# A change to a kernel

A Trainium2 kernel in raw Bass. Each change is traced through the code before it is run; then its result is given, and at the end why.

## The inputs

From the reference program:

~~~python
kernel_name = 'mk_conv_seq_d2_conv_nhwc512_r4_3c9ce2'
~~~

The reference program's inputs, by name, type and shape:

~~~text
x: float32 [4, 32, 32, 128]
L0_conv_attn_mask: float32 [16, 64, 64]
L0_conv_norm1_g: float32 [128]
L0_conv_norm1_b: float32 [128]
L0_conv_qkv_w: float32 [384, 128]
L0_conv_qkv_b: float32 [384]
L0_conv_proj_w: float32 [128, 128]
L0_conv_proj_b: float32 [128]
L0_conv_norm2_g: float32 [128]
L0_conv_norm2_b: float32 [128]
L0_conv_fc1_w: float32 [1024, 128]
L0_conv_fc1_b: float32 [1024]
L0_conv_fc2_w: float32 [128, 512]
L0_conv_fc2_b: float32 [128]
L1_conv_Wq: float32 [128, 16]
L1_conv_bq: float32 [16]
L1_conv_Wk: float32 [128, 16]
L1_conv_bk: float32 [16]
L1_conv_Wv: float32 [128, 128]
L1_conv_bv: float32 [128]
L1_conv_gamma: float32 [1]
~~~

## The kernel

This version passes the check below. Parts that the changes do not touch are left out, as marked.

~~~python
from contextlib import ExitStack
import concourse.bass as bass
import numpy as np
from concourse import mybir
F32 = mybir.dt.float32
F16 = mybir.dt.float16
BF16 = mybir.dt.bfloat16
ALU = mybir.AluOpType
ACT = mybir.ActivationFunctionType
AX = mybir.AxisListType
B, H, W, DIM = 4, 32, 32, 128
WIN, SHIFT = 8, 4
# ... lines 13 to 16 left out
PAIRS = WPAIRS * B
TOK = B * H * W
# ... lines 19 to 26 left out
BT = NB // 128
# ... lines 28 to 30 left out
VSCALE = 16.0
# ... lines 32 to 37 left out
def build(nc, t):
    ctx = ExitStack()
    with ctx:
        def sb(name, shape, dt=F32):
            return ctx.enter_context(nc.sbuf_tensor(name, shape, dt))
        def sem(name):
            return ctx.enter_context(nc.semaphore(name))
# ... lines 45 to 76 left out
        x_all = sb("x_all", [128, PAIRS, DIM])
# ... lines 78 to 140 left out
        x2_shifted = sem("x2_shifted")
# ... lines 142 to 172 left out
        def wait(eng, s, value):
            if not isinstance(value, int) or value > 0:
                eng.wait_ge(s, value)
# ... lines 176 to 213 left out
        def mlp_pool(pool):
            def rstd_of(c, u):
                pool.wait_ge(l2_stats, c * 2 + 2)
                wait(pool, l2_norm, c - 1)
                pool.tensor_tensor(veps2[:, u, :], mv2[:, u, :, 1], ln_const[:, 1, :], ALU.add).then_inc(l2_pool, 1)
# ... lines 219 to 229 left out
            def residual(c, u):
                pool.wait_ge(rest_loaded, REST_LOADS)
                wait(pool, x1_ready, c - 1)
                pool.tensor_tensor(xb[:, u], x_all[:, at(c * TPC, TPC)],
                                   proj_b[:].unsqueeze(1).broadcast_to([128, TPC, DIM]), ALU.add).then_inc(xb_ready, 1)
# ... lines 235 to 238 left out
            def shift(c):
                pool.wait_ge(x2_turned, c + 1)
                pool.wait_ge(pads_set, PADS + 2)
                rows = x_all[:, c * TPC:c * TPC + TPC]
                pool.tensor_tensor(rows, rows, gbv[:].unsqueeze(1).broadcast_to([128, TPC, DIM]), ALU.add)\
                    .then_inc(x2_shifted, 1)
# ... lines 245 to 281 left out
            def pads():
                for k, (rows, value) in enumerate(((mh[:], 0.0), (mconst[:], 0.0), (mconst[0:2], 1.0),
# ... lines 284 to 290 left out
        def mlp_pe(pe):
            def fc1(b, v, k):
                if k == 0:
                    pe.wait_ge(l2_ready, b + 1)
                for block_, bank, done, used in ((HBLK + k, GATE_BANK[k % 2], gate_done, silu_done),
                                                 (k, UP_BANK[k % 2], up_done, h_done)):
                    wait(pe, used, b * HBLK + k - 1)
                    for n, (ws, ys) in enumerate(((0, 0), (1, 0), (0, 1))):
# ... lines 299 to 301 left out
            def fc2(b, k):
# ... lines 303 to 310 left out
                for tile in range(TPC):
# ... lines 312 to 315 left out
                    else:
                        for n, (ws, h) in enumerate(((0, hh), (1, hh), (0, hl))):
# ... lines 318 to 321 left out
            def project(c, u):
                pe.wait_ge(at_ready, c + 1)
                wait(pe, x1_ready, c)
                for k in range(TPC):
                    for n, (xs, ws) in enumerate(((0, 0), (0, 1), (1, 0))):
# ... lines 327 to 335 left out
            def turn_a(c, u):
                out = ps[:, at_bank(c), :].bitcast(F16).rearrange("p (t s q) -> p t s q", t=TPC, s=2)
                for s, src in enumerate((ah, al)):
# ... lines 339 to 345 left out
            def turn_x2(c):
                pe.wait_ge(x2_ready, c + 1)
                for k in range(TPC):
                    last = pe.transpose(ps[:, OUT_BANK, 128 * k:128 * k + 128], x_all[:, c * TPC + k, :], ident[:])
# ... lines 350 to 441 left out
        def mlp_dve(dve):
            def hidden(b, k):
# ... lines 444 to 446 left out
                dve.scalar_tensor_tensor(out=hid[:, k, :], in0=ps[:, UP_BANK[k % 2], :],
                                         scalar=fc1_bias[:, k:k + 1], in1=sg[:, k % 2, :], op0=ALU.add,
                                         op1=ALU.mult).then_inc(h_done, 1)
            def residual_sum(c, u):
# ... lines 451 to 453 left out
                dve.scalar_tensor_tensor(out=x1[:, u].rearrange("p t q -> p (t q)"), in0=ps[:, PRJ_BANK, :],
                                         scalar=1.0 / WSCALE, in1=xb[:, u].rearrange("p t q -> p (t q)"),
                                         op0=ALU.mult, op1=ALU.add).then_inc(x1_ready, 1)
# ... lines 457 to 461 left out
            def total(c, u):
                dve.wait_ge(h_used, c * HBLK + HBLK)
                dve.scalar_tensor_tensor(out=x_all[:, c * TPC:c * TPC + TPC].rearrange("p t q -> p (t q)"),
                                         in0=ps[:, OUT_BANK, :], scalar=1.0 / (WSCALE * WSCALE),
                                         in1=x1[:, u].rearrange("p t q -> p (t q)"), op0=ALU.mult,
                                         op1=ALU.add).then_inc(x2_ready, 1)
# ... lines 468 to 473 left out
            def normalise(c, u):
                dve.wait_ge(l2_rstd, c + 1)
                wait(dve, l2_turned, c - 1)
                for k in range(TPC):
                    last = dve.tensor_scalar(yn[:, u, 128 * k:128 * k + 128], x1[:, u, k, :],
                                             rstd2[:, u, k:k + 1], nmr2[:, u, k:k + 1], ALU.mult, ALU.add)
# ... lines 480 to 490 left out
            def first_maxima():
# ... lines 492 to 498 left out
                for side in range(0, 128, 64):
                    last = dve.scalar_tensor_tensor(out=mh[:, 0, :, side + 1], in0=mh[:, 0, :, side], scalar=-MSCALE,
                                                    in1=mx[:, 0:BT], op0=ALU.mult, op1=ALU.add)
# ... lines 502 to 562 left out
            def bias():
                dve.wait_ge(rest_loaded, REST_LOADS)
                dve.wait_ge(fc1_b_sum, 1)
                dve.tensor_tensor(fc1_bias[:], ps[:, at_bank(0), 0:2 * HBLK], fc1_b[:], ALU.add)\
# ... lines 567 to 571 left out
        def mlp_act(act):
            def gate(b, k):
                act.wait_ge(gate_done, b * HBLK + k + 1)
                wait(act, h_done, b * HBLK + k - 1)
                act.activation(sg[:, k % 2, :], ps[:, GATE_BANK[k % 2], :], ACT.Silu,
                               bias=fc1_bias[:, HBLK + k:HBLK + k + 1], scale=1.0 / WSCALE).then_inc(silu_done, 1)
            def high_of_h(b, k):
                act.wait_ge(h_done, b * HBLK + k + 1)
                wait(act, h_used, b * HBLK)
                act.activation(hh[:, k, :], hid[:, k, :], ACT.Copy).then_inc(hh_done, 1)
            def high_of_a(c, u):
# ... lines 583 to 585 left out
                act.activation(ah[:, u].rearrange("p t d -> p (t d)"),
                               a_all[:, at(c * TPC, TPC)].rearrange("p t e h d -> p (t e h d)"), ACT.Copy)\
                    .then_inc(a_hi, 1)
            def high_of_y(c, u):
                act.wait_ge(l2_turned, c + 1)
                act.activation(y_t[:, u, 0, :], ps[:, YT_BANK, :], ACT.Copy).then_inc(l2_hi, 1)
# ... lines 592 to 630 left out
            def early(left):
                if left == 5:
                    act.wait_ge(fc1_w_scaled, 1)
                    act.activation(fc1_w16[:, 0, :], w_scaled[:], ACT.Copy).then_inc(fc1_w_hi, 1)
                if left == 2:
                    high_of_y(0, 0)
                if left == 1:
                    act.wait_ge(fc1_b_ready, 2)
                    act.activation(warm2[:], fc1_bias[:, 0:1], ACT.Silu)
                    act.activation(fc2_ws[:].rearrange("p k d -> p (k d)"), fc2_w[:].rearrange("p k d -> p (k d)"),
                                   ACT.Copy, scale=WSCALE).then_inc(fc2_w_scaled, 1)
                    act.wait_ge(fc2_w_scaled, 1)
                    act.activation(fc2_w16[:, 0].rearrange("p k d -> p (k d)"),
                                   fc2_ws[:, 0:SPLIT].rearrange("p k d -> p (k d)"), ACT.Copy).then_inc(fc2_w_hi, 1)
# ... lines 645 to 649 left out
            def weights():
                act.wait_ge(rest_loaded, REST_LOADS)
                act.wait_ge(qkv_w_lo, 1)
                act.activation(w_scaled[:], fc1_w[:], ACT.Identity, bias=0.0, scale=gains[:, 2:3])\
                    .then_inc(fc1_w_scaled, 1)
            return body, early, at_first, weights, turned_x2
        with ExitStack() as st:
# ... lines 657 to 712 left out
            def _(sp):
                for c in range(CHUNKS):
                    sp.dma_start(x_all[:, TPC * c:TPC * c + TPC, :],
                                 t["x"][:, TPC * c:TPC * c + TPC, :]).then_inc(x_loaded[c], 16)
                    if c == 2:
                        sp.wait_ge(qkv_loaded, 32)
                        sp.wait_ge(turn_loaded, 16)
                        sp.dma_start(mask_f[:], t["mask"]).then_inc(mask_loaded, 16)
                for dst, name in REST:
                    sp.dma_start(dst[:], t[name]).then_inc(rest_loaded, 16)
                sp.wait_ge(keys_set, 1)
                def body(n, it, w):
                    r = w % BUFS
                    if valid(n, -1):
                        sp.wait_ge(qt_ready, n + 2)
                        if at_step(n, 1):
                            sp.wait_ge(keys_set, 2)
                        for j in range(2 if at_step(n, -1) else 4):
                            rows = slice(ROWS * j, ROWS * j + ROWS)
                            sp.dma_start(k_t[rows, (r + 1) % BUFS, j], qk_t[rows, (r + 1) % 2, 1]).then_inc(kz_ready[(r + 1) % 2], 16)
                steps(sp, body, nothing)
            def pe_pairs(pe):
# ... lines 735 to 752 left out
                def project(out, i, cols):
                    for n, (xs, ws) in enumerate(((0, 0), (0, 1), (1, 0))):
# ... lines 755 to 788 left out
                def body(n, it, w, parts):
# ... lines 790 to 825 left out
                    if valid(n, 3):
                        wait(pe, plo_done, n - 2)
                        wait(pe, norm_done, n - 3)
                        for hp in range(HP):
                            out = pv_ps[:, hp].rearrange("p e r d -> p (e r d)")
                            for k, (p, vals) in enumerate(((p_hi, v_hi), (p_hi, v_lo), (p_lo, v_hi))):
# ... lines 832 to 851 left out
            def _(dve):
# ... lines 853 to 856 left out
                def ln_stats_of(c):
                    dve.wait_ge(x_loaded[c], 16)
                    for k in range(TPC):
                        last = dve.bn_stats(stats[:, c, k, :], x_all[:, TPC * c + k, :])
# ... lines 861 to 865 left out
                def ln_norm_of(c):
                    dve.wait_ge(ln_rstd, c + 1)
                    wait(dve, ln_turned, c - 3)
                    for k in range(TPC):
                        last = dve.tensor_scalar(xn[:, c % 4, 128 * k:128 * k + 128], x_all[:, TPC * c + k, :],
                                                 rstd[:, c, k:k + 1], nmr[:, c, k:k + 1], ALU.mult, ALU.add)
# ... lines 872 to 884 left out
                dve.tensor_tensor(b_sum[:], ps[0:33, S_BANK, 0:3 * DIM], qkv_b[:], ALU.add).then_inc(qkv_b_ready, 1)
# ... lines 886 to 957 left out
            def _(act):
# ... lines 959 to 966 left out
                def copy(out, in_):
                    return act.activation(out, in_, ACT.Copy)
# ... lines 969 to 972 left out
                def ln_norm_of(c, tiles=range(TPC)):
                    act.wait_ge(ln_rstd, c + 1)
                    wait(act, ln_turned, c - 3)
                    for k in tiles:
                        last = act.activation(xn[:, c % 4, 128 * k:128 * k + 128], x_all[:, TPC * c + k, :],
                                              ACT.Identity, bias=nmr[:, c, k:k + 1], scale=rstd[:, c, k:k + 1])
# ... lines 979 to 985 left out
                act.activation(w_scaled[:, 0:3 * DIM], qkv_w[:], ACT.Identity, bias=0.0, scale=gains[:, 0:1])\
# ... lines 987 to 993 left out
                def body(n, it, w):
# ... lines 995 to 1015 left out
                    if at_step(n, 0):
                        ln_norm_of(3)
                        act.wait_ge(attn_loaded, 16 * len(ATTN))
                        act.activation(proj_ws[:], proj_w[:], ACT.Copy, scale=WSCALE).then_inc(proj_w_scaled, 1)
# ... lines 1020 to 1049 left out
            def _(pool):
                for k, (part, value) in enumerate(((v_hi[:], 0.0), (v_lo[:], 0.0),
# ... lines 1052 to 1059 left out
                def ln_rstd_of(c):
                    pool.wait_ge(ln_stats, 2 * c + 2)
                    pool.tensor_tensor(veps[:, c, :], mv[:, c, :, 1], ln_const[:, 1, :], ALU.add).then_inc(ln_pool, 1)
# ... lines 1063 to 1069 left out
                pool.wait_ge(qkv_w_hi, 1)
                pool.tensor_tensor(qkv_w16[:, 1, :], w_scaled[:, 0:3 * DIM], qkv_w16[:, 0, :], ALU.subtract)\
                    .then_inc(qkv_w_lo, 1)
                pool.wait_ge(rows_set, 3)
                def body(n, it, w):
                    r = w % BUFS
                    u = r % 2
                    k = (r + 2) % BUFS
                    if valid(n, -2):
                        pool.wait_ge(rope_done, n + 3)
                        wait(pool, lo_done, n + 2)
                        pool.tensor_tensor(
                            rot[:, u].rearrange("p a h (s d) -> p (a h) s d", s=2),
                            ta[:, u].rearrange("p a h (s d) -> p (a h) s d", s=2),
                            tb[:, u].rearrange("p a h (s d) -> p (a h) s d", s=2)[:, :, ::-1, :], ALU.add)\
                            .then_inc(r_done, 1)
                    if valid(n, 2):
                        pool.wait_ge(phi_done, n - 1)
                        pool.tensor_tensor(p_lo[:, u], e_buf[:, u], p_hi[:, u], ALU.subtract).then_inc(plo_done, 1)
                    if valid(n, -2):
                        pool.wait_ge(hi_done, n + 3)
                        pool.tensor_tensor(q_rows[:, k, :, 16:24], rot[:, u, 0], q_rows[:, k, :, 0:8], ALU.subtract)
                        pool.memset(q_rows[:, k, :, MAXROW:MAXROW + 2], 0.0)
                        pool.tensor_tensor(k_rows[:, u, :, 8:16], rot[:, u, 1], k_rows[:, u, :, 0:8], ALU.subtract)\
                            .then_inc(lo_done, 1)
                    if at_step(n, -1):
                        ln_rstd_of(2)
                        pool.memset(k_t[:, 2:BUFS].bitcast(F32), 0.0).then_inc(keys_set, 1)
                        ln_rstd_of(3)
                        pool.wait_ge(mask_known, 1)
                        with pool.If(pool.value_load(mask_any[0:1, 0:1].bitcast(mybir.dt.int32)) > 0):
                            pool.wait_ge(mask_hi, 1)
                            pool.tensor_tensor(mrest[:].rearrange("p s w k -> p (s w k)"),
                                               mask_f[:].rearrange("p s w k -> p (s w k)"),
                                               mask16[:, 0].rearrange("p s w k -> p (s w k)"), ALU.subtract)\
                                .then_inc(mask_mid, 1)
                            pool.wait_ge(mask_mid, 1)
                            pool.tensor_copy(mask16[:, 1].rearrange("p s w k -> p (s w k)"),
                                             mrest[:].rearrange("p s w k -> p (s w k)")).then_inc(mask_mid, 1)
                            pool.wait_ge(mask_mid, 2)
                            pool.tensor_tensor(mask16[:, 2].rearrange("p s w k -> p (s w k)"),
                                               mrest[:].rearrange("p s w k -> p (s w k)"),
                                               mask16[:, 1].rearrange("p s w k -> p (s w k)"), ALU.subtract)\
                                .then_inc(mask_lo, 1)
                    if isinstance(n, int) and 0 <= n < 4:
                        ln_rstd_of(4 + n)
                    if at_step(n, 1):
                        pool.wait_ge(proj_w_hi, 1)
                        pool.tensor_tensor(proj_w16[:, 1, :], proj_ws[:], proj_w16[:, 0, :], ALU.subtract)\
                            .then_inc(proj_w_lo, 1)
                steps(pool, body, mlp_pool(pool)[1])
        until_mlp.close()
        x2_all = sb("x2_all", [128, TOK])
        sg = sb("sg", [128, 2, CHUNK])
        hid = sb("hid", [128, HBLK, CHUNK])
        hh = sb("hh", [128, SPLIT, CHUNK], F16)
        hl = sb("hl", [128, SPLIT, CHUNK], F16)
        mh = sb("mh", [128, 2, BT, 128], F16)
        mconst = sb("mconst", [128, 128], F16)
        val = sb("val", [128, 2, 2, BT, DIM + 4], F16)
        fg_done = sem("fg_done")
        fg_hi = sem("fg_hi")
        fg_ready = sem("fg_ready")
        y_ready = [sem(f"y_ready{k}") for k in range(3)]
        v4_done = sem("v4_done")
        v4_hi = sem("v4_hi")
        v4_ready = sem("v4_ready")
        s4_done = sem("s4_done")
        max4_done = sem("max4_done")
        mh_hi = sem("mh_hi")
        mh_ready = sem("mh_ready")
        mt_done = sem("mt_done")
        mrow_ready = sem("mrow_ready")
        st4_done = sem("st4_done")
        exp4_done = sem("exp4_done")
        eh_done = sem("eh_done")
        el_done = sem("el_done")
        el_last = sem("el_last")
        pvb_done = sem("pvb_done")
        pv4_done = sem("pv4_done")
# ... lines 1150 to 1155 stand in the diff
        E_BUFS, H_BUFS, LAG, AHEAD = 3, 4, 2, 9
        TILES = B * BT
        PADS = 8
        gbv = sb("gbv", [128, DIM])
        warm4 = sb("warm4", [128, 1])
        fg_bm = sb("fg_bm", [128, 1])
        fgh = sb("fgh", [128, 2, 512], F16)
        xr = sb("xr", [128, 3, NB], F16)
        yr = sb("yr", [128, 3, NB], F16)
        mrows = sb("mrows", [128, 2, NB], F16)
        mx = sb("mx4", [128, TILES])
        mxh = sb("mxh", [128, BT, 2])
        e4 = sb("e4", [128, E_BUFS, NB])
# ... lines 1169 to 1174 stand in the diff
        def two(bank):
            return ps[:, bank:bank + 2, :].rearrange("p a b -> p (a b)")
        def blocks(j):
            return range(3 * j, min(3 * j + 3, BT))
        def fg_count(b, h):
            return 2 * b + h + 1
        def fg_bank(b, h):
            return ((FIRST_BANK, FIRST_BANK), (PRJ_BANK, YT_BANK))[b][h] if b < 2 else AUX
        def v_bank(b, h):
            return (PRJ_BANK, YT_BANK)[h] if b == 0 else AUX
        def tokens(b, first, count):
            return x2_all[:, b * NB + first:b * NB + first + count]
        def project_fg(pe, b, h):
            pe.matmul(ps[:, fg_bank(b, h), :], fg_w[:], tokens(b, 512 * h, 512), start=True, stop=True)\
                .then_inc(fg_done, 1)
        def four_tiles(pe, b, h, bank, right):
            for k in range(4):
                last = pe.matmul(ps[:, bank, 128 * k:128 * k + 128], tokens(b, 512 * h + 128 * k, 128), right,
                                 start=(k == 0), stop=True, skip_group_check=True)
            return last
        def project_v(pe, b, h):
            four_tiles(pe, b, h, v_bank(b, h), wv[:]).then_inc(v4_done, 1)
        def turn_maxima(pe, b, bank):
            pe.wait_ge(mh_ready, b * BT + BT)
            out = ps[:, bank, :].bitcast(F16)
            for n in range(BT):
                last = pe.transpose(out[:, 128 * n:128 * n + 128], mh[:, b % 2, n, :], ident16[:])
            last.then_inc(mt_done, 1)
        def factors(dve):
            dve.wait_ge(pads_set, PADS)
            dve.scalar_tensor_tensor(out=gbv[:], in0=bv[:, 0], scalar=cols[:, 1:2], in1=bv[:, 1], op0=ALU.mult,
                                     op1=ALU.add).then_inc(pads_set, 1)
            dve.tensor_scalar(fg_bm[:], fg_b[:, 0:1], fg_b[:, 1:2], None, ALU.mult).then_inc(pads_set, 1)
        def rows_of(dve, b, h):
            count = fg_count(b, h)
            dve.wait_ge(fg_hi, count)
            if b == 3:
                dve.wait_ge(st4_done, BT)
            dve.scalar_tensor_tensor(out=xr[:, b % 3, 512 * h:512 * h + 512], in0=ps[:, fg_bank(b, h), :],
                                     scalar=fg_b[:, 0:1], in1=fgh[:, count % 2, :], op0=ALU.add,
                                     op1=ALU.subtract).then_inc(fg_ready, 1)
        def low_values(dve, b, h):
            dve.wait_ge(v4_hi, 2 * b + h + 1)
            dve.scalar_tensor_tensor(out=val[:, b % 2, 1, 4 * h:4 * h + 4, 0:DIM],
                                     in0=ps[:, v_bank(b, h), :].rearrange("p (n d) -> p n d", n=4),
                                     scalar=VSCALE, in1=val[:, b % 2, 0, 4 * h:4 * h + 4, 0:DIM],
                                     op0=ALU.mult, op1=ALU.subtract).then_inc(v4_ready, 1)
        def maxima_turned(dve, b, bank):
            dve.wait_ge(mt_done, b + 1)
            if b >= 2:
                dve.wait_ge(st4_done, (b - 1) * BT)
            dve.tensor_copy(mrows[:, b % 2, :], ps[:, bank, :].bitcast(F16)).then_inc(mrow_ready, 1)
        def high_rows(act, b, h):
            count = fg_count(b, h)
            act.wait_ge(fg_done, count)
            wait(act, fg_ready, count - 2)
            act.activation(fgh[:, count % 2, :], ps[:, fg_bank(b, h), :], ACT.Identity, bias=fg_bm[:],
                           scale=fg_b[:, 1:2]).then_inc(fg_hi, 1)
        def high_values(act, b, h):
            act.wait_ge(v4_done, 2 * b + h + 1)
            wait(act, pv4_done, (b - 1) * BT)
            act.activation(val[:, b % 2, 0, 4 * h:4 * h + 4, 0:DIM],
                           ps[:, v_bank(b, h), :].rearrange("p (n d) -> p n d", n=4), ACT.Copy,
                           scale=VSCALE).then_inc(v4_hi, 1)
        def mlp_steps(eng, body):
            for c in range(1, CHUNKS + 2):
                body(c, c % 2)
        @block.gpsimd
        def _(pool):
            body, early = mlp_pool(pool)
            mlp_steps(pool, body)
        def pe_mlp(pe):
            body, early, bias, turn_x2 = mlp_pe(pe)
            mlp_steps(pe, body)
        @block.vector
        def _(dve):
            body, early, bias = mlp_dve(dve)
            mlp_steps(dve, body)
        @block.scalar
        def _(act):
            body, early, at_first, weights, turned_x2 = mlp_act(act)
            act.wait_ge(fc1_b_ready, 2)
            mlp_steps(act, body)
        def by_vector(key):
            return key >= TILES - BT and key % 2 == 1
        def wait_low(eng, key):
            if by_vector(key):
                eng.wait_ge(el_last, (key - TILES + BT) // 2 + 1)
            elif key >= 0:
                eng.wait_ge(el_done, key + 1 - max(0, key - TILES + BT + 1) // 2)
        def other_half(eng, b, h, side):
            eng.wait_ge(fg_ready, fg_count(b, h))
            part = slice(512 * h, 512 * h + 512)
            rows, other = slice(64 * side, 64 * side + 64), slice(64 - 64 * side, 128 - 64 * side)
            eng.dma_start(yr[rows, b % 3, part], xr[other, b % 3, part]).then_inc(y_ready[b % 3], 16)
        def maxima_of_step(T):
            if T == 0:
                tiles = (BT, T + AHEAD)
            elif T % BT == 0:
                tiles = (T + AHEAD, T + AHEAD + 1)
            elif T % BT == 1 and T > 1:
                tiles = ()
            else:
                tiles = (T + AHEAD,)
            return [k for k in tiles if k < TILES]
        def pe_last(pe):
            def scores(k):
                b, n, bank = k // BT, k % BT, S4
                if n == 0:
                    pe.wait_ge(y_ready[b % 3], 64 * (b // 3 + 1))
                pe.wait_ge(max4_done, k)
                if k == BT:
                    pe.wait_ge(v4_ready, 2)
                cols = slice(128 * n, 128 * n + 128)
                pe.matmul(ps[:, bank, :], xr[0:64, b % 3, cols], yr[0:64, b % 3, 0:512], start=True, stop=True)
                pe.matmul(ps[:, bank + 1, :], yr[64:128, b % 3, cols], xr[64:128, b % 3, 512:1024], start=True,
                          stop=True).then_inc(s4_done, 1)
            def scores_turned(T):
                b, n = T // BT, T % BT
                if n == 0:
                    pe.wait_ge(mrow_ready, b + 1)
                wait(pe, exp4_done, T)
                cols = slice(128 * n, 128 * n + 128)
                pe.matmul(ps[:, ST4, :], yr[0:64, b % 3, cols], xr[0:64, b % 3, 0:512], start=True, stop=False,
                          skip_group_check=True)
                pe.matmul(ps[:, ST4 + 1, :], xr[64:128, b % 3, cols], yr[64:128, b % 3, 512:1024], start=True,
                          stop=False, skip_group_check=True)
                pe.matmul(ps[:, ST4, :], mconst[0:64, :], mrows[0:64, b % 2, 0:512], start=False, stop=True,
                          skip_group_check=True)
                pe.matmul(ps[:, ST4 + 1, :], mconst[64:128, :], mrows[64:128, b % 2, 512:1024], start=False,
                          stop=True, skip_group_check=True).then_inc(st4_done, 1)
            def values(T):
                b, m = T // BT, T % BT
                if m == 0:
                    pe.wait_ge(v4_ready, 2 * b + 2)
                pe.wait_ge(eh_done, T + 1)
                def term(j, i, n, weights, part, first, last):
                    return pe.matmul(pv4[:, j, i, 0:DIM + 1], weights[:, T % H_BUFS, 128 * n:128 * n + 128],
                                     val[:, b % 2, part, m, 0:DIM + 1], start=first, stop=last,
                                     skip_group_check=True)
# ... lines 1315 to 1321 stand in the diff
                    wait_low(pe, T)
                    for j in range(3):
                        for i, n in enumerate(blocks(j)):
                            last = term(j, i, n, el, 0, False, False)
                    last.then_inc(pv4_done, 1)
                else:
                    wait_low(pe, T)
                    for j in range(3):
                        for i, n in enumerate(blocks(j)):
                            term(j, i, n, eh, 0, False, False)
                            term(j, i, n, eh, 1, False, False)
                            last = term(j, i, n, el, 0, False, True)
                        last.then_inc(pvb_done if j < 2 else pv4_done, 1)
            def projections(b, n):
                if n == 0 and b == 0:
                    mlp_pe(pe)[3](CHUNKS - 1)
                if n == 2 and b + 2 < B:
                    pe.wait_ge(mrow_ready, b + 1)
                    pe.wait_ge(x2_done, CHUNKS)
                    project_fg(pe, b + 2, 0)
                if n == 3 and b + 2 < B:
                    pe.wait_ge(fg_ready, fg_count(b + 2, 0))
                    project_fg(pe, b + 2, 1)
                if n == 4 and b + 1 < B:
                    if b + 2 < B:
                        pe.wait_ge(fg_ready, fg_count(b + 2, 1))
                    else:
                        pe.wait_ge(mrow_ready, b + 1)
                    project_v(pe, b + 1, 0)
                if n == 5 and b + 1 < B:
                    pe.wait_ge(v4_ready, 2 * b + 3)
                    project_v(pe, b + 1, 1)
                if n == 7 and b + 1 < B:
                    pe.wait_ge(v4_ready, 2 * b + 4)
                    turn_maxima(pe, b + 1, AUX)
            for T in range(TILES + LAG):
                b, n = T // BT, T % BT
                if T < TILES:
                    scores_turned(T)
                    for k in maxima_of_step(T)[:1]:
                        scores(k)
                    projections(b, n)
                if T >= LAG:
                    values(T - LAG)
                if T < TILES:
                    for k in maxima_of_step(T)[1:]:
                        scores(k)
        @block.tensor
        def _(pe):
            rest, other_pairs = pe_pairs(pe)
            with pe.If(rest < 1):
                other_pairs(1)
                pe_mlp(pe)
                pe_last(pe)
            with pe.If(rest > 0):
                other_pairs(3)
                pe_mlp(pe)
                pe_last(pe)
        @block.vector
        def _(dve):
            dve.wait_ge(pads_set, PADS + 2)
            def maximum_low(k):
                b, n = k // BT, k % BT
                dve.wait_ge(mh_hi, k + 1)
                for half in range(0, 128, 64):
                    last = dve.tensor_scalar(mh[:, b % 2, n, half + 1:half + 2], mh[:, b % 2, n, half:half + 1],
                                             -MSCALE, mx[:, k:k + 1], ALU.mult, ALU.add)
                last.then_inc(mh_ready, 1)
            def maximum(k):
                b, n = k // BT, k % BT
                dve.wait_ge(s4_done, k - BT + 1)
                dve.tensor_reduce(mx[:, k:k + 1], two(S4), AX.X, ALU.max, negate=True).then_inc(max4_done, 1)
                if n > 0:
                    maximum_low(k - 1)
                dve.wait_ge(max4_done, k + 1)
                if n == 0 and b >= 2:
                    dve.wait_ge(mt_done, b - 1)
                for half in range(0, 128, 64):
                    last = dve.tensor_scalar(mh[:, b % 2, n, half:half + 1], mx[:, k:k + 1], 1.0 / MSCALE, None,
                                             ALU.mult)
# ... lines 1402 to 1423 stand in the diff
                                                    op1=ALU.add)
                last.then_inc(o_ready, 1)
            for T in range(TILES + LAG):
                b, n = T // BT, T % BT
                if n == 7 and b + 1 < B:
                    maxima_turned(dve, b + 1, AUX)
                for k in maxima_of_step(T)[:1]:
                    maximum(k)
                if b < B:
                    if n in (2, 3) and b + 2 < B:
                        rows_of(dve, b + 2, n - 2)
                    if n in (4, 5) and b + 1 < B:
# ... lines 1436 to 1452 stand in the diff
                wait_low(act, T - E_BUFS)
# ... lines 1454 to 1459 stand in the diff
                    high_values(act, b + 1, n - 4)
# ... lines 1461 to 1480 stand in the diff
                for h in range(2):
                    for side in range(2):
                        other_half(sp, b, h, side)
            for b in range(B):
                if b >= 1:
                    store(b - 1)
                if b + 2 < B:
                    for h in range(2):
                        for side in range(2):
                            other_half(sp, b + 2, h, side)
            store(B - 1)
            for u in range(2):
                sp.wait_ge(stored[u], 48 * (B // 2))
def _rope_tables():
    d1 = HD // 4
    inv = (10000.0 ** (-(np.arange(d1, dtype=np.float32) / d1))).astype(np.float32)
    pos = np.arange(WIN, dtype=np.float32)
    ang = pos[:, None] * inv
    rows = np.broadcast_to(ang[:, None, :], (WIN, WIN, d1)).reshape(WTOK, d1)
    cols = np.broadcast_to(ang[None, :, :], (WIN, WIN, d1)).reshape(WTOK, d1)
    a = np.concatenate([rows, cols], 1).astype(np.float32)
    cos, sin = np.cos(a), np.sin(a)
    c = np.concatenate([cos, cos], 1)
    s = np.concatenate([sin, -sin], 1)
    table = np.stack([c, s]) / WSCALE
    both = np.stack([table * HD ** -0.5, table], 2)
    both = np.concatenate([both, both], 1)
    return np.ascontiguousarray(both.transpose(1, 0, 2, 3)).astype(np.float32)
def kernel(**inputs):
    import concourse.bacc as bacc
    from concourse.bass_utils import run_bass_kernel_spmd
    def a(name):
        return np.asarray(inputs[name])
    def L0(name):
        return a("L0_conv_" + name)
    def L1(name):
        return a("L1_conv_" + name)
    x = np.roll(a("x"), (-SHIFT, -SHIFT), (1, 2))
    nh, nw = H // WIN, W // WIN
    x = x.reshape(B, nh, WIN, nw, WIN, DIM).transpose(0, 1, 3, 2, 4, 5).reshape(PAIRS, 2 * WTOK, DIM)
    ch = np.arange(DIM).reshape(HP, 2, HD).transpose(1, 0, 2).reshape(DIM)
    qkv_w, qkv_b = L0("qkv_w"), L0("qkv_b")
    proj = L0("proj_w")[:, ch].T
    mask = L0("attn_mask")
    both = np.stack([mask.transpose(1, 0, 2), mask.transpose(2, 0, 1)], 1)
    fc1_b = L0("fc1_b").reshape(2 * HBLK, 128).T
    low = np.repeat(np.array([0, 0, 1, 1, 0, 1, 0, 1], np.float32), CQK)
    sel = np.zeros((33, 128), np.float16)
    sel[0], sel[32] = 1, 1
    data = {
        "x": x.transpose(1, 0, 2),
        "qkv_w": qkv_w.T,
        "qkv_b": np.broadcast_to(qkv_b, (33, 3 * DIM)),
        "g1b1": np.stack([L0("norm1_g"), L0("norm1_b"), L0("norm2_g"), L0("norm2_b")], 1),
        "ident16": np.eye(128, dtype=np.float16),
        "ident": np.eye(128, dtype=np.float32),
        "sel33": sel,
        "rope": _rope_tables(),
        "mask": np.concatenate([both[:, :, 0::2], both[:, :, 1::2]], 0),
        "identb": np.eye(128, dtype=np.float32).astype(mybir.dt.np(mybir.dt.bfloat16)),
        "proj_w": proj,
        "proj_b": np.broadcast_to(L0("proj_b"), (128, DIM)),
        "fc1_w": L0("fc1_w").T,
        "fc1_b": fc1_b,
        "fc2_w": L0("fc2_w").T.reshape(HBLK, 128, DIM).transpose(1, 0, 2),
        "cols": np.stack([L0("fc2_b"), np.broadcast_to(L1("gamma"), (DIM,))], 1),
        "fg_w": np.concatenate([np.tile(L1("Wq"), (1, 4)), np.tile(L1("Wk"), (1, 4))], 1),
        "fg_b": np.stack([np.concatenate([np.tile(L1("bq"), 4), np.tile(L1("bk"), 4)]), low], 1),
        "wv": L1("Wv"),
        "bv": np.broadcast_to(np.stack([L1("bv"), L0("fc2_b")]), (128, 2, DIM)),
        "ln_const": np.broadcast_to(np.array([-0.5, EPS, -1], np.float32)[:, None], (128, 3, TPC)),
    }
    nc = bacc.Bacc("TRN2", target_bir_lowering=False, num_devices=1)
    arrays, t = {}, {}
    for name, v in data.items():
        v = np.ascontiguousarray(v)
        arrays["in_" + name] = v
        t[name] = nc.dram_tensor("in_" + name, v.shape, mybir.dt.from_np(v.dtype), kind="ExternalInput").ap()
    t["out"] = nc.dram_tensor("out", (B, NB, DIM), F32, kind="ExternalOutput").ap()
    build(nc, t)
    got = run_bass_kernel_spmd(nc, [arrays], core_ids=[0]).results[0]["out"]
    y = np.asarray(got).reshape(B, nh, nw, WIN, WIN, DIM).transpose(0, 1, 3, 2, 4, 5).reshape(B, H, W, DIM)
    return np.roll(y, (SHIFT, SHIFT), (1, 2))
~~~

## The check

Each version is built for the chip and then run in the instruction-level simulator with its race detector on. The run must end, and the outputs must be finite and agree with the reference within bounds. A version can fail by a data race, a semaphore race, a deadlock, NaN or inf, wrong values, a read of memory that it has not written, or a refusal by the build. The simulator fills memory that was never written with NaN and refuses most reads of bytes that still belong to an earlier tile. The race detector takes semaphore waits and drains, with what follows from them, as order. Queue order serves between TensorE's matmuls and transposes, except in the row-tile case below; on another engine it does not order a compute instruction's write after an earlier compute instruction's read, whatever the distance. It also counts as data races, when nothing orders them, two engines on one PSUM bank and 32-partition quadrant, reads included; two matmuls from different row tiles of one tiling mode into one bank and quadrant; and two Pool instructions in which different Q7 cores both read or both write the same 16 partitions, the cores being counted from each operand's start partition. A wait on an engine's compute instruction covers its earlier compute instructions. Most reads of SBUF or PSUM bytes last written under another tensor's name are refused, padding included.

## Change 1, to the kernel above

~~~diff
--- before.py
+++ after.py
@@ -1150,6 +1150,8 @@
         den_done = sem("den_done")
         rec4_done = sem("rec4_done")
         o_ready = sem("o_ready")
+        fin_done = sem("fin_done")
+        o_fin = sem("o_fin")
         stored = [sem(f"stored{u}") for u in range(2)]
         half_done = sem("half_done")
         half_max = sem("half_max")
@@ -1169,6 +1171,7 @@
         eh = sb("eh", [128, H_BUFS, NB], F16)
         el = sb("el", [128, H_BUFS, NB], F16)
         rg = sb("rg", [128, BT])
+        fin = sb("fin", [128, 3, DIM])
         ob = sb("ob", [128, 2, BT, DIM])
         S4, ST4, PV4, AUX = 0, 2, 4, 7
         pv4 = ps[:, PV4:PV4 + 3, 0:3 * (DIM + 4)].rearrange("p k (n d) -> p k n d", n=3)
@@ -1315,7 +1318,10 @@
                 if m < BT - 1:
                     for j in range(3):
                         if m == 0:
-                            wait(pe, o_ready, 3 * (b - 1) + j + 1)
+                            if j == 1:
+                                wait(pe, fin_done, b)
+                            else:
+                                wait(pe, o_ready, 2 * (b - 1) + j // 2 + 1 if b else 0)
                         for i, n in enumerate(blocks(j)):
                             term(j, i, n, eh, 0, m == 0 and i == 0, False)
                             term(j, i, n, eh, 1, False, False)
@@ -1402,22 +1408,23 @@
                 last.then_inc(mh_hi, 1)
                 if n == BT - 1:
                     maximum_low(k)
-            def finish(b, j):
-                u, n = b % 2, blocks(j)
+            def factors_of(b, j):
+                n = blocks(j)
                 if j < 2:
                     dve.wait_ge(pvb_done, 2 * b + j + 1)
                 else:
                     dve.wait_ge(pv4_done, b * BT + BT)
-                wait(dve, o_ready, 3 * b + j)
                 dve.reciprocal(pv4[:, j, 0:len(n), DIM], pv4[:, j, 0:len(n), DIM]).then_inc(den_done, 1)
                 dve.wait_ge(den_done, 3 * b + j + 1)
                 dve.tensor_scalar(rg[:, n[0]:n[-1] + 1], pv4[:, j, 0:len(n), DIM], cols[:, 1:2], None, ALU.mult)\
                     .then_inc(rec4_done, 1)
+            def finish(b, j):
+                u, n = b % 2, blocks(j)
                 if j == 0:
                     dve.wait_ge(x2_shifted, 2 * b + 2)
                     if b >= 2:
                         dve.wait_ge(stored[u], 48)
-                dve.wait_ge(rec4_done, 3 * b + j + 1)
+                dve.wait_ge(rec4_done, 3 * b + max(j, 1) + 1)
                 for i, k in enumerate(n):
                     last = dve.scalar_tensor_tensor(out=ob[:, u, k, :], in0=pv4[:, j, i, 0:DIM],
                                                     scalar=rg[:, k:k + 1], in1=x_all[:, b * BT + k, :], op0=ALU.mult,
@@ -1436,17 +1443,26 @@
                         low_values(dve, b + 1, n - 4)
                 for k in maxima_of_step(T)[1:]:
                     maximum(k)
+                if n == 1 and b >= 1:
+                    factors_of(b - 1, 0)
+                    factors_of(b - 1, 1)
+                    finish(b - 1, 0)
+                    factors_of(b - 1, 2)
+                    finish(b - 1, 2)
                 if b < B:
                     if by_vector(T):
                         dve.wait_ge(eh_done, T + 1)
                         wait(dve, pv4_done, T - H_BUFS + 1)
                         dve.tensor_tensor(el[:, T % H_BUFS, :], e4[:, T % E_BUFS, :], eh[:, T % H_BUFS, :],
                                           ALU.subtract).then_inc(el_last, 1)
-                if n == 1 and b >= 1:
-                    for j in range(3):
-                        finish(b - 1, j)
         @block.scalar
         def _(act):
+            def scaled_outputs(b):
+                act.wait_ge(rec4_done, 3 * b + 2)
+                wait(act, o_fin, b)
+                for i, k in enumerate(blocks(1)):
+                    last = act.activation(fin[:, i, :], pv4[:, 1, i, 0:DIM], ACT.Copy, scale=rg[:, k:k + 1])
+                last.then_inc(fin_done, 1)
             for T in range(TILES):
                 b, n = T // BT, T % BT
                 act.wait_ge(st4_done, T + 1)
@@ -1454,6 +1470,8 @@
                 act.activation(e4[:, T % E_BUFS, :], two(ST4), ACT.Exp).then_inc(exp4_done, 1)
                 if T == 0:
                     mlp_act(act)[4](CHUNKS - 1)
+                if n == 1 and b >= 1:
+                    scaled_outputs(b - 1)
                 if n in (2, 3) and b + 2 < B:
                     high_rows(act, b + 2, n - 2)
                 if n in (4, 5) and b + 1 < B:
@@ -1461,20 +1479,35 @@
                 act.wait_ge(exp4_done, T + 1)
                 wait(act, pv4_done, T - H_BUFS + 1)
                 act.activation(eh[:, T % H_BUFS, :], e4[:, T % E_BUFS, :], ACT.Copy).then_inc(eh_done, 1)
+            scaled_outputs(B - 1)
         @block.gpsimd
         def _(pool):
+            def outputs(b):
+                pool.wait_ge(x2_shifted, 2 * b + 2)
+                if b >= 2:
+                    pool.wait_ge(stored[b % 2], 48)
+                pool.wait_ge(fin_done, b + 1)
+                n = blocks(1)
+                pool.tensor_tensor(ob[:, b % 2, n[0]:n[-1] + 1, :], fin[:],
+                                   x_all[:, b * BT + n[0]:b * BT + n[-1] + 1, :], ALU.add).then_inc(o_fin, 1)
             for T in range(TILES):
+                if T % BT == 1 and T > BT:
+                    outputs(T // BT - 1)
                 if not by_vector(T):
                     pool.wait_ge(eh_done, T + 1)
                     wait(pool, pv4_done, T - H_BUFS + 1)
                     pool.tensor_tensor(el[:, T % H_BUFS, :], e4[:, T % E_BUFS, :], eh[:, T % H_BUFS, :],
                                        ALU.subtract).then_inc(el_done, 1)
+            outputs(B - 1)
         @block.sync
         def _(sp):
             def store(b):
                 for j in range(3):
                     n = blocks(j)
-                    sp.wait_ge(o_ready, 3 * b + j + 1)
+                    if j == 1:
+                        sp.wait_ge(o_fin, b + 1)
+                    else:
+                        sp.wait_ge(o_ready, 2 * b + j // 2 + 1)
                     sp.dma_start(t["out"][b, 128 * n[0]:128 * n[-1] + 128, :].rearrange("(n p) d -> p n d", p=128),
                                  ob[:, b % 2, n[0]:n[-1] + 1, :]).then_inc(stored[b % 2], 16)
             for b in range(2):
~~~

### Trace

1. The hunks, in order.
 - Semaphores `fin_done` and `o_fin` are added.
 - SBUF tensor `fin` [128, 3, DIM] is added, 1536 bytes per partition.
 - PE `values`, m == 0: j == 1 waits `fin_done`; j = 0 and 2 wait `o_ready` with two counts per batch.
 - DVE `finish` splits into `factors_of` (reciprocal, `rg`) and `finish`; `wait(dve, o_ready, 3 * b + j)` goes, and the `rec4_done` value becomes `3 * b + max(j, 1) + 1`.
 - The DVE calls move ahead of the `by_vector` work; `finish(.,1)` is no longer called.
 - ACT gains `scaled_outputs`, reading pv4 j = 1 and `rg`, writing `fin`.
 - It is called at n == 1 and after the loop.
 - Pool gains `outputs`, adding `fin` and `x_all` into `ob`.
 - SP `store` waits `o_fin` for j == 1 and `2 * b + j // 2 + 1` otherwise.

2. Geometry. BT = 8 and B = 4, so TILES = 32. `blocks(0)` is 0..2, `blocks(1)` is 3..5, `blocks(2)` is 6, 7. `pv4 = ps[:, PV4:PV4 + 3, ...]` puts j = 0, 1, 2 in banks 4, 5, 6. The new ACT read is in bank 5 only.

3. `o_ready` counts. Only `finish(b, 0)` and `finish(b, 2)` run, giving 2b+1 and 2b+2. PE at b = 1: j = 0 waits 2·0+0+1 = 1, j = 2 waits 2·0+1+1 = 2. At b = 3 these are 5 and 6. At b = 0 the conditional expression gives 0 and no wait is issued. `store(3)` waits 7 and 8, the final count being 8. Every printed user of `o_ready` was changed together.

4. `rec4_done` and `den_done`. The DVE call order is factors 0, factors 1, finish 0, factors 2, finish 2. The counts after the factors are 3b+1, 3b+2, 3b+3, agreeing with `dve.wait_ge(den_done, 3 * b + j + 1)`. `finish(b,0)` waits 3b+2, already issued; `finish(b,2)` waits 3b+3. Each read of `rg` by DVE thus has a wait behind its write, and DVE never waits on something issued later on its own queue.

5. Does ACT collide with DVE in bank 5? DVE touches bank 5 in the reciprocal and tensor_scalar of `factors_of(b, 1)`, the latter incrementing `rec4_done` to 3b+2. ACT has `act.wait_ge(rec4_done, 3 * b + 2)`. Afterwards DVE reads banks 4, 6 and 7 (`AUX`) and, for maxima, 0 and 1. The Trainium skill's PSUM page makes reads against reads by two engines a collision in one bank and quadrant; here the banks differ or the wait separates them.

6. Does PE overwrite bank 5 too soon? Batch b's first matmul there follows `wait(pe, fin_done, b)`, and `fin_done` reaches b when `scaled_outputs(b-1)` ends; its last activation carries the increment, covering the earlier two. Bank 4 is released by `finish(b-1,0)` and bank 6 by `finish(b-1,2)`. DVE's write to column DIM of bank 5 precedes ACT's wait, so it is covered transitively.

7. The removed wait `wait(dve, o_ready, 3 * b + j)`: is `rg` now rewritten while still being read? DVE queue order would not order a write after an earlier read.
 - Columns 0:3 are rewritten in `factors_of(b,0)` after `pvb_done` 2b+1. That increment is on a PE matmul following PE's wait for `o_ready` 2(b-1)+1, hence after the old reader.
 - Columns 6:8 go through `pv4_done` b·8+8 and `o_ready` 2(b-1)+2.
 - Columns 3:6, now read by ACT, go through `pvb_done` 2b+2 and PE's `fin_done` b.
 The path through PE replaces the wait in all three cases.

8. `fin`. ACT writes tiles i = 0..2 fully, 128 columns each; Pool reads after `pool.wait_ge(fin_done, b + 1)`. ACT's rewrite for batch b follows `wait(act, o_fin, b)`, meaning `outputs(b-1)` finished. No byte is read before it is written, and no overlap remains.

9. `ob`. Pool writes blocks 3:6, DVE 0:3 and 6:8, which are disjoint. For b ≥ 2 Pool waits `stored[b % 2]` at 48, three DMAs of 16. Could `store(2)` contribute to that 48? Its first DMA needs `o_ready` 5, from `finish(2,0)`, which itself waited for 48; its j = 1 DMA needs Pool's own `o_fin`. So the first 48 come only from `store(b-2)`. `store` j == 1 waits `o_fin` b+1, the Pool write. `x_all` is covered by `pool.wait_ge(x2_shifted, 2 * b + 2)`, the same condition DVE uses.

10. Deadlock, first trip at T = 9.
 - PE runs `scores_turned(9)` (needs `exp4_done` 9) and then `values(7)`, needing `eh_done` 8 and `el_done` 8, both from earlier trips of ACT and Pool.
 - It raises `pvb_done` 1, 2 and `pv4_done` 8.
 - DVE has no maxima here (`T % BT == 1` gives an empty tuple) and runs the factors.
 - ACT, having issued exp 9, gets `rec4_done` 2 and raises `fin_done` 1; Pool adds.
 - PE at T = 10 needs `exp4_done` 10, already issued, and then `values(8)` with `fin_done` 1.
 No cycle appears.
 SP reaches `store(0)` before `other_half(3, ...)`, but `o_fin` 1 depends on nothing from that half.

11. Middle and last trips. At T = 25 DVE delays `el_last` for key 25 behind `factors_of(2, 2)`, which needs `values(23)`; key 23 is Pool's, done at its T = 23. Pool waits `fin_done` 3 before skipping key 25; ACT needs `o_fin` 2, raised at Pool T = 17. `values(25)` comes at PE T = 27, later than all of these. `finish(2,0)` needs `store(0)`, free since T = 9. At the end DVE T = 33 has b = 4, n = 1 and runs factors for batch 3; ACT's tail needs `rec4_done` 11 and `o_fin` 3; Pool's tail needs `fin_done` 4; SP waits 96. All counts are reached.

12. Operand legality. Pool's three operands are SBUF, each [128, 3, 128], starting at partition 0, so the core split coincides and PSUM is untouched. ACT reads fp32 PSUM and writes SBUF with a `[128,1]` scale and function Copy. The Trainium skill allows scale as a per-partition SBUF pointer whichever function is used, though other pointer scales in the kernel sit on `ACT.Identity`. The printed lines do not show the builder refusing Copy. Copy is in every table set, so no harm to Exp follows.

13. Values and space. ACT computes pv·rg, Pool adds `x_all`: the same fp32 formula, perhaps with one more rounding. The SBUF total cannot be formed from the printed lines; the growth is 1.5 KiB and two semaphores.

14. Weighing. No fault follows from the printed lines. The riskiest access is ACT's read of bank 5 between DVE and PE, closed by `act.wait_ge(rec4_done, 3 * b + 2)` before and `wait(pe, fin_done, b)` after. The remaining doubts are space and the pointer scale on Copy. The forecast is that the version will pass.

Verdict before the run: it passes the check (chance of passing: 87 in 100).

### Result

The version passed the check. It also gave the right result on a Trainium2 chip.

## Why change 1 passed

A near version deadlocked:

~~~text
DeadlockException: Deadlock detected!
simulate(): machine quiescent with 41 timeline(s) still parked — deadlock:
  core 0 I-13140: parked on SemWait { wait: SyncWait { sync_type: semaphore, id: 217, ant_name: Some("eh_done"), wait_mode: sem_ge_imm, wait_value: Some(26), wait_reg: None }, receive_overhead_ns: 11 }
  core 0 I-13381: parked on SemWait { wait: SyncWait { sync_type: semaphore, id: 223, ant_name: Some("rec4_done"), wait_mode: sem_ge_imm, wait_value: Some(8), wait_reg: None }, receive_overhead_ns: 4 }
[cut]
~~~

From that version to this one:

~~~diff
--- before.py
+++ after.py
@@ -1444,4 +1444,10 @@
                 for k in maxima_of_step(T)[1:]:
                     maximum(k)
+                if n == 1 and b >= 1:
+                    factors_of(b - 1, 0)
+                    factors_of(b - 1, 1)
+                    finish(b - 1, 0)
+                    factors_of(b - 1, 2)
+                    finish(b - 1, 2)
                 if b < B:
                     if by_vector(T):
@@ -1450,10 +1456,4 @@
                         dve.tensor_tensor(el[:, T % H_BUFS, :], e4[:, T % E_BUFS, :], eh[:, T % H_BUFS, :],
                                           ALU.subtract).then_inc(el_last, 1)
-                if n == 1 and b >= 1:
-                    factors_of(b - 1, 0)
-                    factors_of(b - 1, 1)
-                    finish(b - 1, 0)
-                    factors_of(b - 1, 2)
-                    finish(b - 1, 2)
         @block.scalar
         def _(act):
~~~

The place most likely to break is T = 25, the only step with `b < B` where `n == 1`, `b >= 1` and `by_vector(T)` all hold (keys from 24 up, odd). There ACT runs `scaled_outputs(2)`, which waits `rec4_done` 3·2+2 = 8, before the Copy that raises `eh_done` to 26. DVE's key-25 work waits `eh_done` 26, and DVE raises `rec4_done` to 8 in `factors_of(2, 1)`.

In the near version the `by_vector` block came first. DVE then parked on `eh_done` 26 while ACT parked on `rec4_done` 8, each wait standing before the increment that the other needed. The message shows exactly these two semaphores and values.

In this version the block `factors_of(b - 1, 0)` to `finish(b - 1, 2)` stands before `if by_vector(T)`. The factors need only PE's `values(23)`, whose low part Pool makes, so `rec4_done` reaches 8, ACT goes on to `eh_done` 26, and DVE's subtraction follows. At T = 9 and 17 `by_vector` is false, and batch 3 is finished at T = 33, past `b < B`.

The rule comes from the code and the message: each engine takes its waits in program order, so two engines must not each wait ahead of the increment that the other needs. The chip run of this version was right; the near version on a chip is not run.

The trace in hindsight. Step 11 decided it: it reached T = 25 and put `el_last` for key 25 "behind `factors_of(2, 2)`", needing only `values(23)`. It left out the tightest edge: ACT's `eh_done` 26 stands behind `scaled_outputs(2)`. Step 14 accordingly named bank 5 as the riskiest access, not this order.

The counts recheck: `rec4_done` 11, `o_fin` 3, `fin_done` 4 and 96 at the end.

Step 13's "one more rounding" was a guess. The space total and the builder's acceptance of a pointer scale on Copy were left open; the pass settles both, and the chip result agrees.

To carry over. When work moved to another engine adds a wait inside that engine's loop, list what it issues after that wait in the same trip, and check that the engine raising the awaited semaphore does not wait first for any of it, including in trips where a special branch such as `by_vector` applies.
